# Adjacency loading regrouped into two-chunk units: schedule tables, staging buffers, load thresholds and packing views

A Trainium2 kernel in raw Bass, reviewed for correctness before it was run.

## The reference

~~~python
import numpy as np
import jax
import jax.numpy as jnp
def _softmax(x, axis=-1):
    return jax.nn.softmax(x, axis=axis)
def _gelu(x):
    return jax.nn.gelu(x, approximate=True)
def _silu(x):
    return jax.nn.silu(x)
def _sigmoid(x):
    return jax.nn.sigmoid(x)
def _layernorm(x, axis=-1, eps=1e-05):
    m = jnp.mean(x, axis=axis, keepdims=True)
    v = jnp.var(x, axis=axis, keepdims=True)
    return (x - m) / jnp.sqrt(v + eps)
def _scatter_add(tgt, idx, src, axis=0):
    return tgt.at[idx].add(src)
def _segment_sum(src, seg, n):
    return jax.ops.segment_sum(src, seg, n)
kernel_name = 'mk_adj_resnorm_d2_adj_r2_7cbf16'
def setup_inputs(seed: int=0):
    np.random.seed(seed)
    _w = jnp.asarray
    def _rec_inputs():
        import jax
        import jax.numpy as jnp
        _gk = jax.random.key(seed)
        x = -0.0005207 + 1.001 * jax.random.normal(jax.random.fold_in(_gk, 1), (8192, 128), jnp.float32)
        _a = jax.random.bernoulli(jax.random.fold_in(_gk, 2), 0.000976562, (8192, 8192))
        _a = jnp.logical_or(_a, jnp.swapaxes(_a, -1, -2))
        _a = jnp.logical_or(_a, jnp.eye(8192, dtype=bool))
        adj = _a.astype(jnp.int32)
        return (x, adj)
    x, adj = _rec_inputs()
    def _L0_gnn_setup():
        import jax, jax.numpy as jnp
        import numpy as np
        N = 4096
        IN_F = 128
        OUT_F = 128
        key = jax.random.key(seed)
        k_v, k_adj, k1, k2, k3, kb = jax.random.split(key, 6)
        stdv = 1.0 / np.sqrt(OUT_F)
        V = jax.random.normal(k_v, (N, IN_F), dtype=jnp.float32)
        adj = jax.random.randint(k_adj, (N, N), 0, 4, dtype=jnp.int32)
        w1 = jax.random.uniform(k1, (IN_F, OUT_F), jnp.float32, -stdv, stdv)
        w2 = jax.random.uniform(k2, (IN_F, OUT_F), jnp.float32, -stdv, stdv)
        w3 = jax.random.uniform(k3, (IN_F, OUT_F), jnp.float32, -stdv, stdv)
        bias = jax.random.uniform(kb, (OUT_F,), jnp.float32, -stdv, stdv)
        return {'V': V, 'adj': adj, 'w1': w1, 'w2': w2, 'w3': w3, 'bias': bias}
    _L0_gnn_all = _L0_gnn_setup()
    _L0_gnn_in = {k: v for k, v in _L0_gnn_all.items() if k in ('w1', 'w2', 'w3', 'bias')}
    del _L0_gnn_all
    def _L1_gnn_setup():
        import jax, jax.numpy as jnp
        import numpy as np
        NEG_INF = -9000000000000000.0
        LEAKY_SLOPE = 0.01
        key = jax.random.key(seed)
        ks = jax.random.split(key, 8)
        N, D = (4096, 128)
        X = jax.random.normal(ks[0], (N, D), dtype=jnp.float32)
        adj = jax.random.randint(ks[1], (N, N), 0, 2, dtype=jnp.int32)
        W = jax.random.normal(ks[2], (D, D), dtype=jnp.float32) * (1.0 / np.sqrt(D))
        b = jax.random.normal(ks[3], (D,), dtype=jnp.float32) * 0.01
        we1 = jax.random.normal(ks[4], (D, 1), dtype=jnp.float32) * (1.0 / np.sqrt(D))
        be1 = jax.random.normal(ks[5], (1,), dtype=jnp.float32) * 0.01
        we2 = jax.random.normal(ks[6], (D, 1), dtype=jnp.float32) * (1.0 / np.sqrt(D))
        be2 = jax.random.normal(ks[7], (1,), dtype=jnp.float32) * 0.01
        return {'X': X, 'adj': adj, 'W': W, 'b': b, 'we1': we1, 'be1': be1, 'we2': we2, 'be2': be2}
    _L1_gnn_all = _L1_gnn_setup()
    _L1_gnn_in = {k: v for k, v in _L1_gnn_all.items() if k in ('W', 'b', 'we1', 'be1', 'we2', 'be2')}
    del _L1_gnn_all
    return {'x': x, 'adj': adj, 'L0_gnn_w1': _L0_gnn_in['w1'], 'L0_gnn_w2': _L0_gnn_in['w2'], 'L0_gnn_w3': _L0_gnn_in['w3'], 'L0_gnn_bias': _L0_gnn_in['bias'], 'L1_gnn_W': _L1_gnn_in['W'], 'L1_gnn_b': _L1_gnn_in['b'], 'L1_gnn_we1': _L1_gnn_in['we1'], 'L1_gnn_be1': _L1_gnn_in['be1'], 'L1_gnn_we2': _L1_gnn_in['we2'], 'L1_gnn_be2': _L1_gnn_in['be2']}
def reference(x, adj, L0_gnn_w1, L0_gnn_w2, L0_gnn_w3, L0_gnn_bias, L1_gnn_W, L1_gnn_b, L1_gnn_we1, L1_gnn_be1, L1_gnn_we2, L1_gnn_be2):
    import jax
    import jax.numpy as jnp
    def _L0_gnn_ref(V, adj, w1, w2, w3, bias):
        import jax, jax.numpy as jnp
        import numpy as np
        N = 4096
        IN_F = 128
        OUT_F = 128
        o1 = jnp.matmul((adj == 1).astype(jnp.float32), jnp.matmul(V, w1))
        o2 = jnp.matmul((adj == 2).astype(jnp.float32), jnp.matmul(V, w2))
        o3 = jnp.matmul((adj == 3).astype(jnp.float32), jnp.matmul(V, w3))
        return o1 + o2 + o3 + bias
    def _L1_gnn_ref(X, adj, W, b, we1, be1, we2, be2):
        import jax, jax.numpy as jnp
        import numpy as np
        NEG_INF = -9000000000000000.0
        LEAKY_SLOPE = 0.01
        h = X @ W.T + b
        e1 = h @ we1 + be1
        e2 = h @ we2 + be2
        e = e1 + e2.T
        e = jnp.where(e >= 0, e, LEAKY_SLOPE * e)
        scores = jnp.where(adj > 0, e, NEG_INF)
        attention = jax.nn.softmax(scores, axis=1)
        return attention @ h
    x = _layernorm(x + _L0_gnn_ref(x, adj, L0_gnn_w1, L0_gnn_w2, L0_gnn_w3, L0_gnn_bias), axis=-1)
    x = _layernorm(x + _L1_gnn_ref(x, adj, L1_gnn_W, L1_gnn_b, L1_gnn_we1, L1_gnn_be1, L1_gnn_we2, L1_gnn_be2), axis=-1)
    return x
_drawn_inputs = setup_inputs
def setup_inputs(seed=0):
    import zlib
    import numpy as np
    out = dict(_drawn_inputs(seed))
    spreads = {}
    factors = {'L1_gnn_b': 6.752}
    for name, (base, spread) in spreads.items():
        noise = np.random.default_rng([zlib.crc32(name.encode()), seed]).standard_normal(out[name].shape)
        drawn = base * np.exp(spread * noise) if base else spread * noise
        out[name] = jnp.asarray(drawn.astype(out[name].dtype))
    for name, factor in factors.items():
        out[name] = (out[name] * factor).astype(out[name].dtype)
    return out
~~~

## The kernel before

This version passed the check below.

Parts that the change does not touch are left out, as marked.

~~~python
import math
from contextlib import ExitStack
import concourse.bass as bass
from concourse import mybir
F32, BF16, F16 = mybir.dt.float32, mybir.dt.bfloat16, mybir.dt.float16
U8, I8, U16, U32, I32 = mybir.dt.uint8, mybir.dt.int8, mybir.dt.uint16, mybir.dt.uint32, mybir.dt.int32
F8A, F8B, F8C = mybir.dt.float8e4, mybir.dt.float8e5, mybir.dt.float8e3
ALU = mybir.AluOpType
ACT = mybir.ActivationFunctionType
AX = mybir.AxisListType.X
ds = bass.ds
P = 128
D = 128
NS = 8
RB = 8
SR = RB * P
JC = 8
CC = JC * P
GT = 4
GR = GT * P
NCH = 8
K = NS * NCH
MASK = 0x1010
BIT = (4, 6, 5, 7, 0, 2, 1, 3)
ODD = 0xCCCC
HIGH = 2.0 ** -5
LOW = 64.0
QSC = 16.0
T2MAX = 5.8
SLOPE = 0.01
EPS = 1e-5
NO_EDGE = -9e15
LO = 2048.0
START = 5
EARLY = {
# ... lines 36 to 41 left out
    6: [(12, [0, 1, 2, 3]), (13, [0, 1, 2, 3])],
}
def plan():
    segs, slots, seen = [], [], {}
    for b, part in EARLY.items():
        segs += part
        n = sum(len(c) for _, c in part)
        slots += [NCH * (b + 1) + START + (i * NCH // n if n >= 6 else i) for i in range(n)]
        for g, c in part:
            seen.setdefault(g, set()).update(c)
    for g in range(2 * NS):
        segs.append((g, [c for c in range(NS) if c not in seen.get(g, ())]))
    early = len(slots)
    slots += [max(K + START, slots[-1] + 1) + i for i in range(16 * NS - early)]
    return segs, slots
SEGS, SLOTS = plan()
LOWS = len(SEGS) - 2 * NS
NQ = len(SEGS)
BATCH = [(q, g, c, i == 0, i == len(cols) - 1)
         for q, (g, cols) in enumerate(SEGS) for i, c in enumerate(cols)]
NB = len(BATCH)
END = [max(m for m in range(NB) if BATCH[m][0] == q) for q in range(NQ)]
PRIOR = [max([p for p in range(q) if SEGS[p][0] == SEGS[q][0]], default=None) for q in range(NQ)]
ADDS = [q for q in range(NQ) if PRIOR[q] is not None]
HOME = [k % 4 if k < 28 else (0, 1, 4)[(k - 28) % 3] if k < 54 else k % 2 for k in range(K)]
LAST = [max([p for p in range(k) if HOME[p] == HOME[k]], default=None) for k in range(K)]
FILL = [HOME[:k + 1].count(HOME[k]) for k in range(K)]
ASK = [max(-1 if p is None else p for p in LAST[:k + 1]) for k in range(K)]
GUEST = {n: max(k for k in range(K) if HOME[k] == n) for n in (2, 3, 4)}
AFTER = 9
AGAIN = (K, K + 1, K + 2)
ROOM = max(m for m in range(NB) if SLOTS[m] <= K + START) + 3
GATE = [m % 2 if m < ROOM else (2, (ROOM - 2) % 2, (ROOM - 1) % 2)[(m - ROOM) % 3] for m in range(NB)]
HELD = [max([p for p in range(m) if GATE[p] == GATE[m]], default=None) for m in range(NB)]
NSLOT = SLOTS[-1] + 1
assert NB == 128
def at(k):
    return [m for m in range(NB) if SLOTS[m] == k]
def ended(m):
    return [q for q in range(NQ) if END[q] == m]
def build(nc, x, adj, w1, w2, w3, bias, W, b, we1, be1, we2, be2, out):
    N = x.shape[0]
    JB = N // P
    assert N == NS * SR
    with ExitStack() as ctx:
        def sb(name, shape, dt):
            return ctx.enter_context(nc.sbuf_tensor(name, shape, dt))
        def sem(name):
            return ctx.enter_context(nc.semaphore(name))
        x1_dram = nc.dram_tensor("x1_scratch", (N, D), F32).ap()
        e1_dram = nc.dram_tensor("e1_scratch", (NS, RB, P), F32).ap()
        e2_dram = nc.dram_tensor("e2_scratch", (JB, P), F32).ap()
        part_dram = nc.dram_tensor("part_scratch", (2 * NS, P, GR), F32).ap()
        E_raw = sb("edges", [P, NS * JB * P], U8)
        tab_raw = sb("tables", [P, NS * 4 * JC * D], F16)
        in_raw = sb("adj_in", [P, 4 * 4 * CC], U8)
        seen = sb("seen", [P, 2 * CC], U16)
        pk = sb("packed", [P, CC], U8)
        pkb = sb("packed_bf16", [P, CC], BF16)
        U0 = sb("edge_masks", [P, 2 * JC * GR], U8)
        UP = sb("pos_masks", [P, 2 * JC * GR], U8)
        GN = sb("neg_masks", [P, 2 * JC * GR], U8)
# ... lines 104 to 107 left out
        ac = sb("a_c_rows", [P, 2, GR], F32)
        tab = tab_raw[:, :].rearrange("p (c k j d) -> p c k j d", c=NS, k=4, j=JC)
        v_hl = tab_raw[:, 4 * 4 * JC * D:].rearrange("p (k j d) -> p k j d", k=2, j=JB)
        x_in = E_raw[:, 4 * JB * P:].bitcast(F32).rearrange("p (j d) -> p j d", d=D)
        yT8 = yT[:, :, :].rearrange("p h (t d) -> p (h t) d", d=D)
        xr = [in_raw[:, 4096 * n:4096 * (n + 1)].bitcast(F32).rearrange("p (t d) -> p t d", d=D) for n in range(3)]
        xr_b = in_raw[:, 3 * 4096:].bitcast(F32).rearrange("p (t d) -> p t d", d=D)
        num = in_raw[:, 0:4 * GT * (D + 1)].bitcast(F32).rearrange("p (t d) -> p t d", d=D + 1)
        v2_0, v2_1, ob0, ob1 = [in_raw[:, 4096 + 2048 * n:4096 + 2048 * (n + 1)].bitcast(F32)
                                .rearrange("p (t d) -> p t d", d=D) for n in range(4)]
        v2, out_sb = [v2_0, v2_1], [ob0, ob1]
# ... lines 119 to 136 left out
        h_col = sb("h_col", [P, 1], F32)
        cols = sb("cols", [P, 6, JB], F32)
        e1c, t2, bq, dq, t2n, t2c = [cols[:, n, :] for n in range(6)]
        e1T = sb("e1_turned", [RB, P], F32)
# ... lines 141 to 150 left out
        flag = sb("flag", [P, 1], I32)
        h_sb = E_raw[:, 0:JB * D * 4].bitcast(F32).rearrange("p (j c) -> p j c", c=D)
        g_v = tab_raw[:, 0:JB * 2 * D].rearrange("p (j c) -> p j c", c=2 * D)
        score = E_raw[:, JB * D * 4:].bitcast(F32)
        e2_row = tab_raw[:, JB * 2 * D:].bitcast(F32)
        adj_row = in_raw[:, :].bitcast(BF16)
        g_adj = UP[:, 0:4096].bitcast(BF16).rearrange("p (t c) -> p t c", t=GT)
        g_adjT = GN[:, 0:4096].bitcast(BF16).rearrange("p (n c) -> p n c", n=2)
        w_sb = [w1_sb] + [GN[:, 4096 + 512 * n:4096 + 512 * (n + 1)].bitcast(F32) for n in range(2)]
        g_xg, y_tmp = xg[:, 0:GT, :], xg[:, GT:, :]
        yT_sb, v_sb = yT8[:, 0:GT, :], yT8[:, GT:, :]
        x1_sb, x1T_sb = X1[:, 0:GT, :], X1[:, GT:, :]
        prob_T = U0[:, 0:2048].bitcast(F32).rearrange("p (t c) -> p t c", t=GT)
        x1_tile, v_tile, out_tile = [U0[:, 2048 + 512 * n:2048 + 512 * (n + 1)].bitcast(F32) for n in range(3)]
        e2_T = U0[0:JB, 3584:4096].bitcast(F32)
        tile_col = U0[:, 4096:4096 + 32].bitcast(F32)
        stats, mv = st2, mv2
        var, sd, rs = var2, sd2, rs2
        e12 = cols[:, 0:2, :]
        tt, lt = cols[:, 2, :], cols[:, 3, :]
        ps = ctx.enter_context(nc.psum_tensor("ps", [P, 8, GR], F32))
        psT = ps[:, 2, :].bitcast(BF16)
        o_bank = ps[:, 3, :].rearrange("p (t c) -> p t c", t=GT)
        def z_bank(q, k):
            return ps[:, 4 + 2 * (q % 2) + k, :]
        def pr(f, t):
            n = (t % 2) * (D + 1)
            return ps[:, 2 * (f % 2) + t // 2, n:n + D + 1]
        E0, E1 = ps[:, 6, :], ps[:, 7, :]
        E0t, E1t = [e.rearrange("p (t c) -> p t c", t=GT) for e in (E0, E1)]
        y_high, y_low = ps[:, 4, :], ps[:, 5, :]
        y_high_t, y_low_t = [y.rearrange("p (t c) -> p t c", t=GT) for y in (y_high, y_low)]
        homes = [in_raw[:, 0:8192], in_raw[:, 8192:16384],
                 tab_raw[:, 2 * 4 * JC * D:3 * 4 * JC * D].bitcast(U8),
                 tab_raw[:, 3 * 4 * JC * D:4 * 4 * JC * D].bitcast(U8),
                 E_raw[:, (NS - 1) * JB * P:]]
        gate_bufs = [GN[:, 0:4096], GN[:, 4096:8192],
                     yT[:, :, :].rearrange("p h i -> p (h i)").bitcast(U8)]
        def half(k, h):
            return homes[HOME[k]][:, 4096 * h:4096 * (h + 1)]
        def bits_of(S, c):
            n = (S * JB + c * JC) * P
            return E_raw[:, n:n + CC]
        def sems(*names):
            return [sem(n) for n in names]
        s_x, s_w, s_ident, s_const, s_spread, s_less = sems(
            "x_in", "weights_in", "identities", "constants", "spread", "W_less_ready")
        s_setup, s_setc = sems("setup_products", "setup_copied")
        s_vh, s_vr, s_vl = sems("x_high", "x_rest", "x_low")
        s_adj = [sem(f"adj_in_{n}") for n in range(5)]
        s_seen, s_p1, s_p2, s_pk, s_conv, s_turn, s_evac, s_u0, s_l0 = sems(
            "seen", "packed_4", "packed_2", "packed_1", "packed_converted", "packed_turned", "edges_ready",
            "edge_masks_ready", "layer0_multiplied")
        s_y, s_xg, s_xb, s_o, s_v, s_st, s_mv, s_var, s_sd, s_rs, s_nm, s_x1 = sems(
            "y_ready", "xg_in", "xb_ready", "o_ready", "v_ready", "stats_ready", "mean_ready", "var_ready",
            "sd_ready", "rs_ready", "minus_mean_ready", "x1_ready")
        s_x1st, s_pe, s_er, s_e1c, s_e1T, s_e1Tc, s_e1st, s_bd = sems(
            "x1_stored", "e_products", "e_sums", "e1_ready", "e1_turned", "e1_turned_copied", "e1_stored", "b_d_ready")
        s_one, s_pt, s_hi, s_lo, s_hp, s_ha = sems(
            "ones_column", "table_products", "table_high", "tables_ready", "h_part", "h_rows_added")
        s_half = sem("packed_4_half")
        s_t2c = sem("t2_bounded")
        s_one2, s_pt2 = sems("ones_column_again", "table_products_again")
        s_xr = [sem(f"x1_again_{n}") for n in range(3)]
# ... lines 215 to 236 left out
        wide_names = ("e2_turned", "e2_copied", "e2_stored", "e2_row_in", "adj_in", "penalty", "score", "leaky",
                      "masked", "max", "max_negated", "exp", "sum", "turned", "copied", "product", "x1_in", "v",
                      "stats", "mean", "var", "sd", "scale", "out", "stored")
        wd = {name: sem("wide_" + name) for name in wide_names}
        W_ALL = 16 * 9
        def ge(eng, s, value):
            if value > 0:
                eng.wait_ge(s, value)
        def block_rows(a, S):
            return a[S * SR:(S + 1) * SR, :].rearrange("(p t) f -> p t f", t=RB)
        def group_rows(a, g):
            return block_rows(a, g // 2)[:, GT * (g % 2):GT * (g % 2 + 1), :]
        def all_stored(e):
            for n in range(2):
                e.wait_ge(s_store[n], 16 * NS)
        def tails(k):
            return [(S, k - 8 * (S + 1)) for S in range(NS) if 0 <= k - 8 * (S + 1) < 8]
        G, NC2 = N // GR, N // GR
        MASKS = [(1.0, w_sb[0]), (2.0, w_sb[1]), (3.0, w_sb[2])]
        NM = len(MASKS)
        def flagged(e):
            e.wait_ge(s_flag, 1)
            return e.If(e.value_load(flag[0:1, 0:1], min_val=0, max_val=1) > 0)
        blk = ctx.enter_context(nc.Block())
        @blk.sync
        def _(e):
            xt = x.rearrange("(j p) f -> p j f", p=P)
            row = lambda a: a.rearrange("(a n) -> a n", a=1).broadcast_to([P, a.shape[0]])
            def x_piece(v):
                e.dma_start(x_in[:, v * JC:(v + 1) * JC, :], block_rows(x, v)).then_inc(s_x, 16)
            def xg_load(S):
                e.dma_start(xg[:, :, :], block_rows(x, S)).then_inc(s_xg, 16)
            x_piece(0)
            for dst, src in [(w1_sb, w1), (W_sb, W), (biases[:, 0:D], row(bias)),
                             (biases[:, 2 * D:2 * D + 1], row(be1)), (biases[:, 2 * D + 1:2 * D + 2], row(be2)),
                             (b_col[:, :], b.rearrange("(p a) -> p a", a=1)), (we[:, 0:1], we1), (we[:, 1:2], we2),
                             (biases[:, D:2 * D], row(b))]:
                e.dma_start(dst, src).then_inc(s_w, 16)
            for v in range(1, NCH):
                e.wait_ge(s_x, 16 * v)
                if v > 1:
                    e.wait_ge(s_adj[HOME[v - 2]], 32 * FILL[v - 2])
                x_piece(v)
            xg_load(0)
            def tail(S):
                e.wait_ge(s_x1, S + 1)
                e.dma_start(block_rows(x1_dram, S), X1[:, :, :]).then_inc(s_x1st, 16)
                e.wait_ge(s_e1Tc, S + 1)
                e.dma_start(e1_dram[S], e1T[:, :]).then_inc(s_e1st, 16)
            def next_rows(S):
                e.wait_ge(s_er, S + 1)
                ge(e, s_lo, min(S + 1, 4))
                xg_load(S + 1)
            def row_of(q):
                g = SEGS[q][0]
                if q >= 2:
                    e.wait_ge(s_gate, END[q - 2] + 1)
                    e.wait_ge(s_min, q - 1)
                e.wait_ge(s_e1st, 16 * (g // 2 + 1))
                e.dma_start(e1row[:, q % 2, :],
                            e1_dram[g // 2:g // 2 + 1, GT * (g % 2):GT * (g % 2 + 1), :]
                            .rearrange("a t p -> a (t p)").broadcast_to([P, GR])).then_inc(s_row[q % 2], 16)
            def part_store(q):
                e.wait_ge(s_ev, q + 1)
                e.dma_start(part_dram[SEGS[q][0]], ac[:, 0, :]).then_inc(s_pst, 16)
            def part_load(q):
                if PRIOR[q] is None:
                    return
                n = ADDS.index(q)
                if n >= 2:
# ... lines 307 to 309 left out
            def x1_load(f):
                if f < 2:
                    e.wait_ge(s_l0, 2 * K)
                else:
                    e.wait_ge(s_v2, f - 1)
                e.wait_ge(s_x1st, 16 * (f // 2 + 1))
# ... lines 316 to 319 left out
            def x1_again(n):
                e.wait_ge(s_pk, K)
                e.wait_ge(s_x1st, 16 * (n + 5))
                e.dma_start(xr[n], block_rows(x1_dram, n + 4)).then_inc(s_xr[n], 16)
            q = 0
            for S in range(NS - 1):
                tail(S)
                for n in range(len(EARLY[S])):
                    row_of(q)
                    if n == 0:
# ... lines 330 to 348 left out
            with flagged(e):
# ... lines 350 to 352 left out
                S = general
                def g_xload(g):
                    e.dma_start(g_xg, x[ds(g * GR, GR), :].rearrange("(t p) f -> p t f", p=P)).then_inc(S["xg_in"], 16)
                def turn_of(g):
                    e.wait_ge(S["x1_ready"], g + 1)
                    e.dma_start(x1_dram[ds(g * GR, GR), :].rearrange("(t p) f -> p t f", p=P), x1_sb)\
                        .then_inc(S["x1_stored"], 16)
                    e.wait_ge(S["x1_stored"], 16 * (g + 1))
                g_xload(0)
                with e.Fori(0, G - 1) as g:
                    turn_of(g)
                    g_xload(g + 1)
                turn_of(G - 1)
                e.wait_ge(wd["e2_copied"], 1)
                e.dma_start(e2_dram, e2_T).then_inc(wd["e2_stored"], 16)
                e.wait_ge(wd["e2_stored"], 16)
                e.dma_start(e2_row, e2_dram.rearrange("(a j) p -> a (j p)", a=1).broadcast_to([P, N]))\
                    .then_inc(wd["e2_row_in"], 16)
                e.sem_inc(wd["stored"], 16)
                with e.Fori(0, JB) as i:
                    e.wait_ge(wd["stored"], 16 * (i + 1))
                    e.dma_start(x1_tile, x1_dram[ds(i * P, P), :]).then_inc(wd["x1_in"], 16)
                    e.wait_ge(wd["out"], i + 1)
                    e.dma_start(out[ds(i * P, P), :], out_tile).then_inc(wd["stored"], 16)
                e.wait_ge(wd["stored"], 16 * (JB + 1))
        @blk.gpsimd
        def _(e):
            def load(k, h):
                S, c = divmod(k, NCH)
                if LAST[k] is None:
                    if HOME[k] == 4:
                        e.wait_ge(s_vl, NCH)
                elif h:
                    e.wait_ge(s_p1, LAST[k] + 1)
                else:
                    e.wait_ge(s_pk, LAST[k] + 1)
                e.dma_start(half(k, h).bitcast(F8C).rearrange("p (b c) -> p b c", b=GT),
                            block_rows(adj, S)[:, GT * h:GT * (h + 1), c * CC:(c + 1) * CC])\
                    .then_inc(s_adj[HOME[k]], 16)
            def loads(k):
                for n in range(K):
                    if ASK[n] == k:
                        for h in range(2):
                            load(n, h)
            loads(-1)
            e.memset(idf, 0.0).then_inc(s_ident, 1)
            e.memset(idb[:, :], 0.0).then_inc(s_ident, 1)
            e.wait_ge(s_ident, 2)
            for m in (idb[:, :], idf):
                e.affine_select(out=m, in_=m, compare_op=ALU.not_equal, fill=1.0, base=0,
                                pattern=[[-1, P]], channel_multiplier=1).then_inc(s_ident, 1)
            def ones_column(S):
                e.wait_ge(s_x1st, 16 * (S + 1))
                e.wait_ge(s_er, S + 1)
                e.memset(X1[:, :, D - 1:D], 1.0).then_inc(s_one, 1)
            def factor(t, S):
                return t[:, JC * S:JC * (S + 1)].unsqueeze(2).broadcast_to([P, RB, D])
            def table_products_again(n):
                e.wait_ge(s_xr[n], 16)
                ge(e, s_lo, 4 + n)
                e.memset(xr[n][:, :, D - 1:D], 1.0).then_inc(s_one2, 1)
                e.wait_ge(s_one2, n + 1)
                e.tensor_tensor(xr_b, xr[n], factor(bq, n + 4), ALU.mult).then_inc(s_pt2, 1)
                e.wait_ge(s_pt2, 2 * n + 1)
                e.tensor_tensor(xr[n], xr[n], factor(dq, n + 4), ALU.mult).then_inc(s_pt2, 1)
            for k in range(K + 6):
                for n, slot in enumerate(AGAIN):
                    if k == slot:
                        table_products_again(n)
# ... lines 422 to 425 left out
            e.wait_ge(s_top, 1)
            e.partition_all_reduce(tops[:, :], top[:, :], P, bass.bass_isa.ReduceOp.max).then_inc(s_all, 1)
            with flagged(e):
                all_stored(e)
                with e.Fori(0, G) as g:
                    e.wait_ge(general["xg_in"], 16 * (g + 1))
                    e.tensor_tensor(g_xg, g_xg, biases[:, 0:D].unsqueeze(1).broadcast_to([P, GT, D]), ALU.add)\
                        .then_inc(general["xb_ready"], 1)
                    for m in range(NM):
                        with e.Fori(0, NC2) as c:
                            e.wait_ge(g_turn, 2 * ((g * NM + m) * NC2 + c) + 2)
                            e.dma_start(g_adj, adj[ds(g * GR, GR), ds(c * GR, GR)]
                                        .rearrange("(t p) c -> p t c", p=P)).then_inc(g_in, 16)
                with e.Fori(0, JB) as i:
                    e.wait_ge(wd["stored"], 16 * (i + 1))
                    e.dma_start(adj_row, adj[ds(i * P, P), :]).then_inc(wd["adj_in"], 16)
        @blk.vector
        def _(e):
            e.memset(seen[:, :], 0).then_inc(s_seen, 1)
            e.memset(ln_q[:, :], math.log(QSC))
            e.memset(onesq, 1.0).then_inc(s_const, 1)
            e.memset(hacc, 0.0).then_inc(s_const, 1)
            def split_rest(v):
                sl = slice(v * JC, (v + 1) * JC)
                e.wait_ge(s_vh, v + 1)
                e.tensor_tensor(x_in[:, sl, :], x_in[:, sl, :], v_hl[:, 0, sl, :], ALU.subtract).then_inc(s_vr, 1)
            def check_and_pack(k):
                e.wait_ge(s_adj[HOME[k]], 32 * FILL[k])
                a8, b8 = half(k, 0), half(k, 1)
                a, bb = a8.bitcast(U32), b8.bitcast(U32)
                w = CC // 4
                e.scalar_tensor_tensor(a, bb, 4, a, ALU.logical_shift_right, ALU.bitwise_or).then_inc(s_p1, 1)
                e.wait_ge(s_p1, k + 1)
                e.wait_ge(s_seen, k + 1)
                e.tensor_tensor(seen[:, :], seen[:, :], a8.bitcast(U16), ALU.bitwise_or).then_inc(s_seen, 1)
                e.wait_ge(s_seen, k + 2)
                low2 = a8[:, 0:2 * CC].bitcast(U16)
                e.tensor_scalar(low2, low2, 0x1111, None, ALU.bitwise_and).then_inc(s_half, 1)
                e.wait_ge(s_half, k + 1)
                e.scalar_tensor_tensor(a[:, 0:2 * w], a[:, 2 * w:], 0x22222222, a[:, 0:2 * w],
                                       ALU.bitwise_and, ALU.bitwise_or).then_inc(s_p2, 1)
                e.wait_ge(s_p2, k + 1)
                ge(e, s_conv, k)
                e.scalar_tensor_tensor(pk[:, :].bitcast(U32), a[:, w:2 * w], 2, a[:, 0:w],
                                       ALU.logical_shift_left, ALU.bitwise_or).then_inc(s_pk, 1)
            def spread(dst, src, h):
                src = src.bitcast(U16).rearrange("p (j i) -> p j i", j=JC)
                dst = dst.bitcast(U16).rearrange("p (j n i) -> p j n i", j=JC, n=GT)
                for n in range(GT):
                    by = 4 - BIT[4 * h + n]
                    shift = ALU.logical_shift_left if by >= 0 else ALU.logical_shift_right
                    ins = e.tensor_scalar(dst[:, :, n, :], src, abs(by), MASK, shift, ALU.bitwise_and)
                return ins
            def edge_masks(k, h):
                e.wait_ge(s_evac, k + 1)
                ge(e, s_l0, 2 * (k - 1) + h + 1)
                spread(U0[:, 4096 * h:4096 * (h + 1)], bits_of(k // NCH, k % NCH), h).then_inc(s_u0, 1)
            def masks(m):
                q, g, c, _, _ = BATCH[m]
                ge(e, s_bat, m - 1)
                u, n = UP[:, 4096 * (m % 2):4096 * (m % 2 + 1)], gate_bufs[GATE[m]]
                spread(u, bits_of(g // 2, c), g % 2).then_inc(s_unp, 1)
                u, n = u.bitcast(U16), n.bitcast(U16)
                e.wait_ge(s_unp, m + 1)
                e.wait_ge(s_gate, m + 1)
                e.tensor_tensor(n, u, n, ALU.bitwise_and).then_inc(s_neg, 1)
                e.wait_ge(s_neg, m + 1)
                e.tensor_tensor(u, u, n, ALU.bitwise_xor).then_inc(s_pos, 1)
# ... lines 494 to 503 left out
            def statistics(S):
# ... lines 505 to 512 left out
                e.wait_ge(s_mv, S + 1)
                e.tensor_scalar(var0[:, :], mv0[:, :, 1], EPS, None, ALU.add).then_inc(s_var, 1)
            def rs_of(S):
                e.wait_ge(s_sd, S + 1)
# ... lines 517 to 519 left out
            def e_sums(S):
                sl = slice(JC * S, JC * (S + 1))
                e.wait_ge(s_x1, S + 1)
                e.wait_ge(s_setc, 1)
                for n, dst in enumerate((yT8, xg[:, :, :])):
                    e.tensor_tensor(dst, X1[:, :, :], u_b[:, n, :].unsqueeze(1).broadcast_to([P, RB, D]),
                                    ALU.mult).then_inc(s_pe, 1)
# ... lines 527 to 531 left out
                e.wait_ge(s_e1c, 2 * S + 1)
                e.tensor_scalar(e1c[:, sl], e1c[:, sl], c_sum[:, :], None, ALU.add).then_inc(s_e1c, 1)
                e.wait_ge(s_er, S + 1)
                e.tensor_scalar(t2c[:, sl], t2[:, sl], T2MAX, -T2MAX, ALU.min, ALU.max).then_inc(s_t2c, 1)
            def rows_sum(S):
                e.wait_ge(s_one, S + 1)
# ... lines 538 to 547 left out
            def exponents(q):
                if q:
                    if q - 1 < LOWS:
                        e.wait_ge(s_pst, 16 * q)
                    else:
                        e.wait_ge(s_proj, q - LOWS)
                e.wait_ge(s_row[q % 2], 16 * (q // 2 + 1))
                for n, by in enumerate((1.0 - SLOPE, SLOPE - 1.0)):
                    ins = e.tensor_scalar(ac[:, n, :], e1row[:, q % 2, :], by, 0.0, ALU.mult, ALU.min)
                ins.then_inc(s_min, 1)
            def collect(q):
# ... lines 559 to 563 left out
                e.wait_ge(s_z, q + 1)
                if PRIOR[q] is not None:
                    n = ADDS.index(q)
                    e.tensor_tensor(ac[:, 0, :], ac[:, 0, :], ac[:, 1, :], ALU.add).then_inc(s_zs, 1)
                    e.wait_ge(s_zs, n + 1)
                    e.wait_ge(s_pld[n % 2], 16 * (n // 2 + 1))
                    e.tensor_tensor(ac[:, 0, :], ac[:, 0, :], part_in[n % 2], ALU.add).then_inc(s_ev, 1)
                else:
                    e.tensor_tensor(ac[:, 0, :], ac[:, 0, :], ac[:, 1, :], ALU.add).then_inc(s_ev, 1)
            def quotients(f):
# ... lines 574 to 577 left out
                for h in range(2):
                    den = ps[:, 2 * (f % 2) + h, 0:2 * (D + 1)].rearrange("p (t c) -> p t c", c=D + 1)[:, :, D]
                    ins = e.tensor_scalar(zr[:, 2 * h:2 * h + 2], den, 0.0, None, ALU.is_equal)
                ins.then_inc(s_zr, 1)
                e.wait_ge(s_zr, f + 1)
# ... lines 583 to 595 left out
            def statistics2(f):
# ... lines 597 to 604 left out
                e.wait_ge(s_mv2, f + 1)
                e.tensor_scalar(var2[:, :], mv2[:, :, 1], EPS, None, ALU.add).then_inc(s_var2, 1)
            def rs2_of(f):
                e.wait_ge(s_sd2, f + 1)
# ... lines 609 to 624 left out
            def weights_spread():
                e.wait_ge(s_w, W_ALL)
                e.wait_ge(s_const, 1)
                e.tensor_scalar(sq1, onesq, we[:, 0:1], None, ALU.mult)
                e.tensor_scalar(sq2, onesq, we[:, 1:2], None, ALU.mult)
                e.tensor_scalar(b_sq, onesq, b_col[:, :], None, ALU.mult).then_inc(s_spread, 1)
                e.tensor_scalar(Wd, W_sb, W_sb[:, D - 1:D], None, ALU.subtract).then_inc(s_less, 1)
                e.wait_ge(s_less, 1)
                e.tensor_copy(Wd[:, D - 1:D], b_col[:, :]).then_inc(s_less, 1)
# ... lines 634 to 644 left out
            def h_sum():
                e.wait_ge(s_hc, 1)
                e.tensor_copy(h_col[:, :], ps[:, 3, 0:1]).then_inc(s_hcc, 1)
                e.wait_ge(s_hcc, 1)
                e.tensor_scalar(hsq, onesq, h_col[:, :], None, ALU.mult).then_inc(s_hsq, 1)
            def h_sum_copied():
                e.wait_ge(s_hw, 1)
                e.tensor_copy(hsumW[:, :], ps[:, 3, 0:D + 1]).then_inc(s_hwc, 1)
            def bounds():
                e.wait_ge(s_seen, K + 1)
                e.tensor_scalar(seen[:, :], seen[:, :], ODD, None, ALU.bitwise_and).then_inc(s_odd, 1)
                e.wait_ge(s_er, NS)
                e.tensor_scalar(t2n, t2, -1.0, None, ALU.mult).then_inc(s_neg2, 1)
                e.memset(top[:, 3:4], 0.0)
                e.reduce_max(top[:, 1:2], t2, AX)
                e.wait_ge(s_neg2, 1)
                e.reduce_max(top[:, 2:3], t2n, AX)
                e.wait_ge(s_odd, 1)
                e.reduce_max(top[:, 0:1], seen[:, :], AX).then_inc(s_top, 1)
            def flag_of():
                e.wait_ge(s_all, 1)
                e.tensor_scalar(fl[:, 0:1], tops[:, 0:1], 1.0, None, ALU.is_ge).then_inc(s_flp, 1)
                e.tensor_tensor(fl[:, 1:2], tops[:, 1:2], tops[:, 2:3], ALU.max).then_inc(s_flp, 1)
                e.wait_ge(s_flp, 2)
                e.scalar_tensor_tensor(flag[:, :], fl[:, 1:2], T2MAX, fl[:, 0:1], ALU.is_gt, ALU.max)\
                    .then_inc(s_flag, 1)
            for k in range(NSLOT):
# ... lines 672 to 677 left out
                for S, off in tails(k):
                    if off == 5 and (S < 4 or S == NS - 1):
                        low(S, yT8, xg[:, :, :])
                for n, slot in enumerate(AGAIN):
                    if k == slot + 2:
                        low(4 + n, xr_b, xr[n])
# ... lines 684 to 723 left out
            with flagged(e):
                all_stored(e)
                S = general
                e.wait_ge(g_vh, 1)
                e.tensor_tensor(h_sb, h_sb, g_v[:, :, 0:D], ALU.subtract).then_inc(g_vr, 1)
                def dve_y(n):
                    e.tensor_scalar(y_tmp, y_low_t, 1.0 / LO, None, ALU.mult).then_inc(S["y_half"], 1)
                    e.wait_ge(S["y_half"], n + 1)
                    e.tensor_tensor(yT_sb, y_high_t, y_tmp, ALU.add).then_inc(S["y_ready"], 1)
                def dve_v(n, g, first_product, final_product):
                    e.wait_ge(S["o_ready"], n + 1)
                    if first_product:
                        e.wait_ge(S["xb_ready"], g + 1)
                    else:
                        e.wait_ge(S["v_ready"], n)
                    e.tensor_tensor(v_sb, E1t, g_xg if first_product else v_sb, ALU.add).then_inc(S["v_ready"], 1)
                    if final_product:
                        e.wait_ge(S["v_ready"], n + 1)
# ... lines 742 to 749 left out
                        e.wait_ge(S["mean_ready"], g + 1)
                        e.tensor_scalar(var[:, :], mv[:, :, 1], EPS, None, ALU.add).then_inc(S["var_ready"], 1)
                def dve_x1(g):
                    e.wait_ge(S["sd_ready"], g + 1)
# ... lines 754 to 768 left out
                with e.Fori(0, G) as g:
                    for m, (value, w) in enumerate(MASKS):
                        with e.Fori(0, NC2) as c:
                            k = (g * NM + m) * NC2 + c
                            e.wait_ge(g_in, 16 * (k + 1))
                            e.tensor_scalar(g_adj, g_adj, value, None, ALU.is_equal).then_inc(g_mask, 1)
                        n = g * NM + m
                        e.wait_ge(g_mul, (n + 1) * NC2)
# ... lines 777 to 786 left out
                e.wait_ge(wd["e2_stored"], 16)
                with e.Fori(0, JB) as i:
                    e.wait_ge(wd["adj_in"], 16 * (i + 1))
                    e.tensor_scalar(adj_row, adj_row, 0.0, NO_EDGE, ALU.is_le, ALU.mult).then_inc(wd["penalty"], 1)
                    e.wait_ge(wd["score"], i + 1)
                    e.scalar_tensor_tensor(score, score, SLOPE, score, ALU.mult, ALU.max)\
                        .then_inc(wd["leaky"], 1)
                    e.wait_ge(wd["penalty"], i + 1)
                    e.wait_ge(wd["leaky"], i + 1)
                    e.tensor_tensor(score, score, adj_row, ALU.add).then_inc(wd["masked"], 1)
                    e.wait_ge(wd["masked"], i + 1)
                    e.reduce_max(mx, score, AX).then_inc(wd["max"], 1)
                    e.wait_ge(wd["max"], i + 1)
                    e.tensor_scalar(nm, mx, -1.0, None, ALU.mult).then_inc(wd["max_negated"], 1)
                    e.wait_ge(wd["exp"], i + 1)
                    e.reduce_sum(den, score, AX).then_inc(wd["sum"], 1)
                    e.wait_ge(wd["sum"], i + 1)
                    e.reciprocal(rden, den).then_inc(wd["scale"], 1)
                    e.wait_ge(wd["scale"], 2 * i + 1)
# ... lines 806 to 813 left out
                    e.wait_ge(wd["mean"], i + 1)
                    e.tensor_scalar(w_var, mv[:, 0, 1:2], EPS, None, ALU.add).then_inc(wd["var"], 1)
                    e.wait_ge(wd["sd"], i + 1)
                    e.reciprocal(w_rs, w_sd).then_inc(wd["scale"], 1)
# ... lines 818 to 822 left out
        def _(e):
# ... lines 824 to 831 left out
            def convert(k):
                e.wait_ge(s_pk, k + 1)
                ge(e, s_turn, k)
                e.activation(pkb[:, :].rearrange("p (j q) -> p j q", j=JC),
                             pk[:, :].rearrange("p (q j) -> p j q", j=JC), ACT.Copy).then_inc(s_conv, 1)
            def edges_of(k):
                e.wait_ge(s_turn, k + 1)
                if k >= 4 * NCH:
                    e.wait_ge(s_vl, NCH)
                if k >= (NS - 1) * NCH:
                    e.wait_ge(s_pk, GUEST[4] + 1)
                e.activation(bits_of(k // NCH, k % NCH), psT, ACT.Copy).then_inc(s_evac, 1)
            def gates(m):
# ... lines 845 to 849 left out
                e.wait_ge(s_row[q % 2], 16 * (q // 2 + 1))
                e.wait_ge(s_er, max(c, g // 2) + 1)
                for j in range(JC):
                    n = GR * j
# ... lines 854 to 891 left out
            def high(S, pb, pd):
                for k, src in ((0, pb), (2, pd)):
# ... lines 894 to 897 left out
                    if S in GUEST:
                        e.wait_ge(s_pk, GUEST[S] + 1)
                    e.activation(tab[:, S, k], src, ACT.Copy).then_inc(s_hi, 1)
            def a_c(q):
# ... lines 902 to 965 left out
            with flagged(e):
                all_stored(e)
                S = general
# ... lines 969 to 985 left out
                e.wait_ge(wd["e2_turned"], 2)
                e.activation(e2_T, E0[0:JB, 0:P], ACT.Copy).then_inc(wd["e2_copied"], 1)
                e.wait_ge(wd["e2_row_in"], 16)
                with e.Fori(0, JB) as i:
# ... lines 990 to 999 left out
        def _(e):
# ... lines 1001 to 1111 left out
            with flagged(e):
                all_stored(e)
                S = general
# ... lines 1115 to 1161 left out
                e.wait_ge(wd["e2_turned"], 1)
                e.transpose(E0[0:JB, 0:P], lt, idf).then_inc(wd["e2_turned"], 1)
                e.wait_ge(wd["e2_copied"], 1)
                e.sem_inc(wd["copied"], 1)
# ... lines 1166 to 1178 left out
_INS = ["x", "adj", "L0_gnn_w1", "L0_gnn_w2", "L0_gnn_w3", "L0_gnn_bias", "L1_gnn_W", "L1_gnn_b",
        "L1_gnn_we1", "L1_gnn_be1", "L1_gnn_we2", "L1_gnn_be2"]
def kernel(**inputs):
# ... lines 1182 to 1186 left out
    for name in _INS:
        a = np.ascontiguousarray(inputs[name])
        arrays[name] = a
        args.append(nc.dram_tensor(name, a.shape, mybir.dt.from_np(a.dtype), kind="ExternalInput").ap())
    out = nc.dram_tensor("out", inputs["x"].shape, F32, kind="ExternalOutput").ap()
# ... lines 1192 to 1194 left out
~~~

## The change

For the first 28 chunks, the change loads the adjacency matrix in pairs of neighbouring column chunks. Each DMA row then covers 2048 columns instead of 1024, and there are fewer, larger transfers. The four 8 KiB staging homes become two 16 KiB twin buffers, in `in_raw` and in the guest part of `tab_raw`. Chunks 0 and 1 stay separate so that work can start early. From chunk 28 on, the old rotation over homes 0, 1 and 4 is kept, and packing works on three-dimensional views of a half.

~~~diff
--- before.py
+++ after.py
@@ -62,13 +62,25 @@
 NB = len(BATCH)
 END = [max(m for m in range(NB) if BATCH[m][0] == q) for q in range(NQ)]
 PRIOR = [max([p for p in range(q) if SEGS[p][0] == SEGS[q][0]], default=None) for q in range(NQ)]
 ADDS = [q for q in range(NQ) if PRIOR[q] is not None]
-HOME = [k % 4 if k < 28 else (0, 1, 4)[(k - 28) % 3] if k < 54 else k % 2 for k in range(K)]
-LAST = [max([p for p in range(k) if HOME[p] == HOME[k]], default=None) for k in range(K)]
-FILL = [HOME[:k + 1].count(HOME[k]) for k in range(K)]
-ASK = [max(-1 if p is None else p for p in LAST[:k + 1]) for k in range(K)]
-GUEST = {n: max(k for k in range(K) if HOME[k] == n) for n in (2, 3, 4)}
+TWIN = 28
+UNITS = [(0,), (1,)] + [(k, k + 1) for k in range(2, TWIN, 2)] + [(k,) for k in range(TWIN, K)]
+HOME = [2 * (k // 2 % 2) if k < TWIN else (0, 1, 4)[(k - TWIN) % 3] if k < 54 else k % 2 for k in range(K)]
+def held(n):
+    k = UNITS[n][0]
+    if 2 <= k < TWIN:
+        return k - 3 if k >= 4 else None
+    if k < TWIN + 2:
+        return TWIN - 3 if k >= TWIN else None
+    return max([p for p in range(TWIN, k) if HOME[p] == HOME[k]], default=None)
+LAST = [held(n) for n in range(len(UNITS))]
+ASK = [max(-1 if p is None else p for p in LAST[:n + 1]) for n in range(len(UNITS))]
+FILL = [0] * K
+for n, unit in enumerate(UNITS):
+    for k in unit:
+        FILL[k] = 2 * sum(HOME[u[0]] == HOME[k] for u in UNITS[:n + 1])
+GUEST = {2: TWIN - 1, 3: TWIN - 1, 4: max(k for k in range(K) if HOME[k] == 4)}
 AFTER = 9
 AGAIN = (K, K + 1, K + 2)
 ROOM = max(m for m in range(NB) if SLOTS[m] <= K + START) + 3
 GATE = [m % 2 if m < ROOM else (2, (ROOM - 2) % 2, (ROOM - 1) % 2)[(m - ROOM) % 3] for m in range(NB)]
@@ -179,16 +191,22 @@
         E0, E1 = ps[:, 6, :], ps[:, 7, :]
         E0t, E1t = [e.rearrange("p (t c) -> p t c", t=GT) for e in (E0, E1)]
         y_high, y_low = ps[:, 4, :], ps[:, 5, :]
         y_high_t, y_low_t = [y.rearrange("p (t c) -> p t c", t=GT) for y in (y_high, y_low)]
-        homes = [in_raw[:, 0:8192], in_raw[:, 8192:16384],
-                 tab_raw[:, 2 * 4 * JC * D:3 * 4 * JC * D].bitcast(U8),
-                 tab_raw[:, 3 * 4 * JC * D:4 * 4 * JC * D].bitcast(U8),
-                 E_raw[:, (NS - 1) * JB * P:]]
+        twins = [in_raw, tab_raw[:, 2 * 4 * JC * D:4 * 4 * JC * D].bitcast(U8)]
+        homes = {0: in_raw[:, 0:8192], 1: in_raw[:, 8192:16384], 4: E_raw[:, (NS - 1) * JB * P:]}
         gate_bufs = [GN[:, 0:4096], GN[:, 4096:8192],
                      yT[:, :, :].rearrange("p h i -> p (h i)").bitcast(U8)]
+        def half_of(unit, h):
+            k = unit[0]
+            if k < TWIN:
+                rows = twins[HOME[k] // 2][:, 8192 * h:8192 * (h + 1)].rearrange("p (b c) -> p b c", b=GT)
+                return rows if len(unit) == 2 else rows[:, :, (k % 2) * CC:(k % 2 + 1) * CC]
+            return homes[HOME[k]][:, 4096 * h:4096 * (h + 1)].rearrange("p (b c) -> p b c", b=GT)
         def half(k, h):
-            return homes[HOME[k]][:, 4096 * h:4096 * (h + 1)]
+            if k < TWIN:
+                return half_of((k - k % 2, k), h)[:, :, (k % 2) * CC:(k % 2 + 1) * CC]
+            return half_of((k,), h)
         def bits_of(S, c):
             n = (S * JB + c * JC) * P
             return E_raw[:, n:n + CC]
         def sems(*names):
@@ -274,9 +292,9 @@
                 e.dma_start(dst, src).then_inc(s_w, 16)
             for v in range(1, NCH):
                 e.wait_ge(s_x, 16 * v)
                 if v > 1:
-                    e.wait_ge(s_adj[HOME[v - 2]], 32 * FILL[v - 2])
+                    e.wait_ge(s_adj[HOME[v - 2]], 16 * FILL[v - 2])
                 x_piece(v)
             xg_load(0)
             def tail(S):
                 e.wait_ge(s_x1, S + 1)
@@ -376,22 +394,23 @@
                     e.dma_start(out[ds(i * P, P), :], out_tile).then_inc(wd["stored"], 16)
                 e.wait_ge(wd["stored"], 16 * (JB + 1))
         @blk.gpsimd
         def _(e):
-            def load(k, h):
+            def load(n, h):
+                k = UNITS[n][0]
                 S, c = divmod(k, NCH)
-                if LAST[k] is None:
+                if LAST[n] is None:
                     if HOME[k] == 4:
                         e.wait_ge(s_vl, NCH)
                 elif h:
-                    e.wait_ge(s_p1, LAST[k] + 1)
+                    e.wait_ge(s_p1, LAST[n] + 1)
                 else:
-                    e.wait_ge(s_pk, LAST[k] + 1)
-                e.dma_start(half(k, h).bitcast(F8C).rearrange("p (b c) -> p b c", b=GT),
-                            block_rows(adj, S)[:, GT * h:GT * (h + 1), c * CC:(c + 1) * CC])\
+                    e.wait_ge(s_pk, LAST[n] + 1)
+                e.dma_start(half_of(UNITS[n], h).bitcast(F8C),
+                            block_rows(adj, S)[:, GT * h:GT * (h + 1), c * CC:(c + len(UNITS[n])) * CC])\
                     .then_inc(s_adj[HOME[k]], 16)
             def loads(k):
-                for n in range(K):
+                for n in range(len(UNITS)):
                     if ASK[n] == k:
                         for h in range(2):
                             load(n, h)
             loads(-1)
@@ -449,25 +468,25 @@
                 sl = slice(v * JC, (v + 1) * JC)
                 e.wait_ge(s_vh, v + 1)
                 e.tensor_tensor(x_in[:, sl, :], x_in[:, sl, :], v_hl[:, 0, sl, :], ALU.subtract).then_inc(s_vr, 1)
             def check_and_pack(k):
-                e.wait_ge(s_adj[HOME[k]], 32 * FILL[k])
+                e.wait_ge(s_adj[HOME[k]], 16 * FILL[k])
                 a8, b8 = half(k, 0), half(k, 1)
                 a, bb = a8.bitcast(U32), b8.bitcast(U32)
-                w = CC // 4
                 e.scalar_tensor_tensor(a, bb, 4, a, ALU.logical_shift_right, ALU.bitwise_or).then_inc(s_p1, 1)
                 e.wait_ge(s_p1, k + 1)
                 e.wait_ge(s_seen, k + 1)
-                e.tensor_tensor(seen[:, :], seen[:, :], a8.bitcast(U16), ALU.bitwise_or).then_inc(s_seen, 1)
+                all_seen = seen[:, :].rearrange("p (b c) -> p b c", b=GT)
+                e.tensor_tensor(all_seen, all_seen, a8.bitcast(U16), ALU.bitwise_or).then_inc(s_seen, 1)
                 e.wait_ge(s_seen, k + 2)
-                low2 = a8[:, 0:2 * CC].bitcast(U16)
+                low2 = a8[:, 0:2, :].bitcast(U16)
                 e.tensor_scalar(low2, low2, 0x1111, None, ALU.bitwise_and).then_inc(s_half, 1)
                 e.wait_ge(s_half, k + 1)
-                e.scalar_tensor_tensor(a[:, 0:2 * w], a[:, 2 * w:], 0x22222222, a[:, 0:2 * w],
+                e.scalar_tensor_tensor(a[:, 0:2, :], a[:, 2:4, :], 0x22222222, a[:, 0:2, :],
                                        ALU.bitwise_and, ALU.bitwise_or).then_inc(s_p2, 1)
                 e.wait_ge(s_p2, k + 1)
                 ge(e, s_conv, k)
-                e.scalar_tensor_tensor(pk[:, :].bitcast(U32), a[:, w:2 * w], 2, a[:, 0:w],
+                e.scalar_tensor_tensor(pk[:, :].bitcast(U32), a[:, 1, :], 2, a[:, 0, :],
                                        ALU.logical_shift_left, ALU.bitwise_or).then_inc(s_pk, 1)
             def spread(dst, src, h):
                 src = src.bitcast(U16).rearrange("p (j i) -> p j i", j=JC)
                 dst = dst.bitcast(U16).rearrange("p (j n i) -> p j n i", j=JC, n=GT)
~~~

## The check

The check is the build for the chip, then a run in the instruction-level simulator with its race detector on. The run must end, and the outputs must be finite and agree with the reference within bounds. The ways it can end:

A. it passes
B. a data race: two accesses to the same memory (SBUF, PSUM or DRAM) that nothing orders, a PSUM bank conflict among them
C. a semaphore race: a wait that different increments can meet, or an increment or clear that is not ordered with a wait and can change what the wait sees
D. deadlock or hang: instructions wait on each other for ever, whether the build finds the cycle, the simulator stops, or the run times out
E. NaN or inf turns up in an output or on the way
F. wrong values: finite, but they differ from the reference by more than the check allows
G. a read of memory that was never written or still holds another tile's data, or an access out of bounds
H. the build refuses the kernel: no space, an operand or instruction that the hardware rules do not allow, or a check of the builder such as low-precision accumulation
I. the chip stops the program with an error

## The review, before the run

**Tables.** `UNITS` is (0), (1), (2,3) … (26,27), then 36 singles, 51 units in all. Pairs start on even k and NCH is 8, so no pair crosses a row block. `HOME` gives 0,0,2,2,0,0,2,2 … up to k=27, then the old pattern.

**Reuse of the buffers.**
- Pair (4,5) has `LAST` = 1 and waits `s_pk` ≥ 2. Pair (6,7) waits for chunk 3, and (26,27) waits for 23. Each is the last chunk of the previous holder.
- Chunks 28 and 29 both wait for 25, the last holder of `in_raw`.
- Chunk 28's h=1 half goes to `in_raw[:, 4096:8192]`. That is rows 2 and 3 of the old twin's h=0 half, so the `s_p1` wait alone would be too weak. `load(n, 0)` has already waited `s_pk` ≥ 26 on the same engine, so it is safe.
- Chunk 30 on home 4 still waits `s_vl`. Chunk 31 waits for 28, and 54 waits for 52.
- `GUEST` for S=2 and 3 is now 27, since both tables lie under the one twin. The table writes come at slots 29 and 37, so waiting for chunk 27 closes no visible cycle.

**Views.** A twin half is [P,4,2048], and a chunk's view is [P,4,1024] with row step 2048. `bitcast(U32)` gives [P,4,256] at aligned offsets. `all_seen` is [P,4,512], matching `a8.bitcast(U16)`. `a[:, 0:2, :]`, `a[:, 2:4, :]` and `a[:, 1, :]` select the same rows as the old flat slices, so values should be unchanged. The remaining build risk is a bitcast of a strided view.

**Progress.** After `loads(k)`, chunks up to k+3 or k+4 have been requested (up to k+5 at k = 25). The tail from chunk 54 ran with only k+2 and passed. `x_piece(6)` now needs chunk 1 packed rather than chunk 0, which is still far behind its use. A hang is unlikely.

**Load semaphores.** `FILL` is 2 for chunk 0, 4 for chunk 1, 2 for (2,3), 6 for (4,5) and 4 for (6,7). At 16 per half these totals agree with the increments, since each unit adds 32. Totals are not enough; the question is which transfers are in flight together.

- For every later unit, the previous fill of that home was waited for and packed before the next is issued. Only the two halves of one unit can then contribute to its threshold.
- Units 0 and 1 are the exception. Both have `LAST` None and `HOME` 0, so `loads(-1)` issues both with no wait between them. Four DMAs are outstanding on `s_adj[0]`, together worth 64.
- `check_and_pack(0)` then runs `e.wait_ge(s_adj[HOME[k]], 16 * FILL[k])` with value 32. Unit 0's first half and unit 1's first half can meet it, as can a mix of partial engine counts, while unit 0's second half is still landing. The sync engine's `x_piece(2)` has the same wait at 32.

The Trainium skill's DMA page says two DMAs in flight sharing one semaphore let an intermediate threshold pass early, and that one queue does not order completions. The old code put chunks 0 to 3 on four separate semaphores. The rest of the kernel keeps the same discipline: `s_xr` has three semaphores, `s_row` is chosen by `q % 2`, `x_piece` waits `s_x` before each new load, and `s_w` is only waited for in full.

The bytes of units 0 and 1 are disjoint, so their writes do not conflict. The fault is the ambiguous wait, which a race detector should report even when the simulated order happens to be kind. It could instead be reported as DVE reading chunk 0 against its DMA. It would pass only if the detector takes one queue's completions as ordered.

The least trusted place is the wait for 32 on `s_adj[0]` with units 0 and 1 both in flight.

A 0.16, B 0.12, C 0.63, D 0.03, E 0.005, F 0.02, G 0.01, H 0.02, I 0.005.

Forecast: C

## The result

The version failed with a semaphore race.

~~~text
SemaphoreRace: DVE (I-922) waits for semaphore $111 adj_in_0 >= 32, which can be met by Pool (I-523) (incremented it to 16), Pool (I-524) (incremented it to 32) and also by Pool (I-525) (incremented it to 48), Pool (I-526) (incremented it to 64): on hardware the wait may pass after either.
~~~

## The repair

A later version passed the same check. Against the failing version:

~~~diff
--- before.py
+++ after.py
@@ -69,22 +69,23 @@
 def held(n):
     k = UNITS[n][0]
     if 2 <= k < TWIN:
         return k - 3 if k >= 4 else None
     if k < TWIN + 2:
         return TWIN - 3 if k >= TWIN else None
     return max([p for p in range(TWIN, k) if HOME[p] == HOME[k]], default=None)
 LAST = [held(n) for n in range(len(UNITS))]
 ASK = [max(-1 if p is None else p for p in LAST[:n + 1]) for n in range(len(UNITS))]
+SIGNAL = [1 if k == 1 else HOME[k] for k in range(K)]
 FILL = [0] * K
 for n, unit in enumerate(UNITS):
     for k in unit:
-        FILL[k] = 2 * sum(HOME[u[0]] == HOME[k] for u in UNITS[:n + 1])
+        FILL[k] = 2 * sum(SIGNAL[u[0]] == SIGNAL[k] for u in UNITS[:n + 1])
 GUEST = {2: TWIN - 1, 3: TWIN - 1, 4: max(k for k in range(K) if HOME[k] == 4)}
 AFTER = 9
 AGAIN = (K, K + 1, K + 2)
 ROOM = max(m for m in range(NB) if SLOTS[m] <= K + START) + 3
 GATE = [m % 2 if m < ROOM else (2, (ROOM - 2) % 2, (ROOM - 1) % 2)[(m - ROOM) % 3] for m in range(NB)]
 HELD = [max([p for p in range(m) if GATE[p] == GATE[m]], default=None) for m in range(NB)]
 NSLOT = SLOTS[-1] + 1
 assert NB == 128
 def at(k):
@@ -287,19 +288,19 @@
             x_piece(0)
             for dst, src in [(w1_sb, w1), (W_sb, W), (biases[:, 0:D], row(bias)),
                              (biases[:, 2 * D:2 * D + 1], row(be1)), (biases[:, 2 * D + 1:2 * D + 2], row(be2)),
                              (b_col[:, :], b.rearrange("(p a) -> p a", a=1)), (we[:, 0:1], we1), (we[:, 1:2], we2),
                              (biases[:, D:2 * D], row(b))]:
                 e.dma_start(dst, src).then_inc(s_w, 16)
             for v in range(1, NCH):
                 e.wait_ge(s_x, 16 * v)
                 if v > 1:
-                    e.wait_ge(s_adj[HOME[v - 2]], 16 * FILL[v - 2])
+                    e.wait_ge(s_adj[SIGNAL[v - 2]], 16 * FILL[v - 2])
                 x_piece(v)
             xg_load(0)
             def tail(S):
                 e.wait_ge(s_x1, S + 1)
                 e.dma_start(block_rows(x1_dram, S), X1[:, :, :]).then_inc(s_x1st, 16)
                 e.wait_ge(s_e1Tc, S + 1)
                 e.dma_start(e1_dram[S], e1T[:, :]).then_inc(s_e1st, 16)
             def next_rows(S):
                 e.wait_ge(s_er, S + 1)
@@ -401,19 +402,19 @@
                 if LAST[n] is None:
                     if HOME[k] == 4:
                         e.wait_ge(s_vl, NCH)
                 elif h:
                     e.wait_ge(s_p1, LAST[n] + 1)
                 else:
                     e.wait_ge(s_pk, LAST[n] + 1)
                 e.dma_start(half_of(UNITS[n], h).bitcast(F8C),
                             block_rows(adj, S)[:, GT * h:GT * (h + 1), c * CC:(c + len(UNITS[n])) * CC])\
-                    .then_inc(s_adj[HOME[k]], 16)
+                    .then_inc(s_adj[SIGNAL[k]], 16)
             def loads(k):
                 for n in range(len(UNITS)):
                     if ASK[n] == k:
                         for h in range(2):
                             load(n, h)
             loads(-1)
             e.memset(idf, 0.0).then_inc(s_ident, 1)
             e.memset(idb[:, :], 0.0).then_inc(s_ident, 1)
             e.wait_ge(s_ident, 2)
@@ -463,19 +464,19 @@
             e.memset(seen[:, :], 0).then_inc(s_seen, 1)
             e.memset(ln_q[:, :], math.log(QSC))
             e.memset(onesq, 1.0).then_inc(s_const, 1)
             e.memset(hacc, 0.0).then_inc(s_const, 1)
             def split_rest(v):
                 sl = slice(v * JC, (v + 1) * JC)
                 e.wait_ge(s_vh, v + 1)
                 e.tensor_tensor(x_in[:, sl, :], x_in[:, sl, :], v_hl[:, 0, sl, :], ALU.subtract).then_inc(s_vr, 1)
             def check_and_pack(k):
-                e.wait_ge(s_adj[HOME[k]], 16 * FILL[k])
+                e.wait_ge(s_adj[SIGNAL[k]], 16 * FILL[k])
                 a8, b8 = half(k, 0), half(k, 1)
                 a, bb = a8.bitcast(U32), b8.bitcast(U32)
                 e.scalar_tensor_tensor(a, bb, 4, a, ALU.logical_shift_right, ALU.bitwise_or).then_inc(s_p1, 1)
                 e.wait_ge(s_p1, k + 1)
                 e.wait_ge(s_seen, k + 1)
                 all_seen = seen[:, :].rearrange("p (b c) -> p b c", b=GT)
                 e.tensor_tensor(all_seen, all_seen, a8.bitcast(U16), ALU.bitwise_or).then_inc(s_seen, 1)
                 e.wait_ge(s_seen, k + 2)
                 low2 = a8[:, 0:2, :].bitcast(U16)
~~~

## Which parts matter

Each of these was run through the same check:

- only the part of the repair at lines 78 to 78 (from `FILL = [0] * K`) of the failing version: failed with a semaphore race, as before
- the repair without its part at lines 81 to 81 (from `FILL[k] = 2 * sum(HOME[u[0]] == HOME[k] for u in UNITS[:n + 1])`) of the failing version: deadlocked ("DeadlockException: Deadlock detected! / simulate(): machine quiescent with 6 timeline(s) still parked — deadlock: /   core 0 I-5386: parked on SemWait { wait: SyncWait { sync_type: semaphore, id: 119, ant_name: Some("packed_1"), wait_mode: sem_ge_imm, wait_value: Some(2), wait_reg: None }, receive_overhead_ns: 4 }")
- the repair without its part at lines 296 to 296 (from `e.wait_ge(s_adj[HOME[v - 2]], 16 * FILL[v - 2])`) of the failing version: passed the check
- the repair without its part at lines 410 to 410 (from `.then_inc(s_adj[HOME[k]], 16)`) of the failing version: failed with a semaphore race, as before
- the repair without its part at lines 472 to 472 (from `e.wait_ge(s_adj[HOME[k]], 16 * FILL[k])`) of the failing version: failed with a data race ("RaceCondition: Single-core race (core 0) / READ(adj_in) without proper synchronization with prior op WRITE(adj_in) that updates adj_in_1 to 32, but this READ only waited on adj_in_1 >= 0. The prior op is SDMA packets on SWDGE queue 0 (qPoolDynamic) engines 0,1,2,3,4,5,6,7,8,9,10,11,12,13,14,15 (#3 on engine 0). / Prior Instruction I-526 :  PL DMACopy out=[dt.float8e3@adj_in_set+9216:[[16384, 128], [2048, 4], [1, 1024]]] in=[dt.int32@adj_set+33792:[[65536, 128], [8192, 4], [1, 1024]]] queue=qPoolDynamic mode=Copy oob_is_err=True cce_op=AluOpType.bypass si")

## Why

**The fault.** Two lines produce it together. `UNITS` begins with the single units (0,) and (1,), and `HOME` gives both the value 0. `held(n)` returns None for both, so `ASK` is -1 for each, and `loads(-1)` issues their four half-loads with no wait between them. All four end in `.then_inc(s_adj[HOME[k]], 16)`, that is, on `s_adj[0]`. In order they bring it to 16, 32, 48 and 64.

The Vector engine then runs `check_and_pack(0)`. `FILL[0]` is 2, so `e.wait_ge(s_adj[HOME[k]], 16 * FILL[k])` waits for 32. That total is right only if the first two loads finish before the other two contribute. Nothing orders them. This is the message: I-523 and I-524 are unit 0's halves, I-525 and I-526 are unit 1's, and the checker holds that increments of either pair may meet the 32.

Chunk 1's own wait, for 64, was sound. It needs all four loads, and the next load on `s_adj[0]`, pair (4,5), first waits for `s_pk` >= 2. The sync engine's wait for v = 2 has the same threshold of 32 on the same semaphore. The tool stopped at the Vector engine's wait.

In the old kernel chunks 0 to 3 had four homes, hence four semaphores. The change still lets one number, `HOME`, choose both the buffer and the semaphore, while two chunks now share a buffer with both loads in flight.

**The repair.** `SIGNAL` equals `HOME` except that chunk 1 signals on `s_adj[1]`, which is otherwise unused until chunk 29. Chunk 29's loads wait for `s_pk` >= 26, long after chunk 1's wait. Now 32 on `s_adj[0]` can come only from unit 0, and 32 on `s_adj[1]` only from unit 1. This is a cure: each wait now proves that its own bytes have landed.

The runs of parts show what each line does:

- The definition of `SIGNAL` alone changes nothing: the semaphore race stays.
- Without the increment line, chunk 1 still adds to `s_adj[0]`, and the race stays.
- Without the `FILL` line the kernel deadlocks. `FILL[1]` stays 4. Pool issues unit 1 in `loads(-1)`, which gives `s_adj[1]` 32. Later, `check_and_pack(1)` waits there for 64. The next increments would come from chunk 29, whose loads wait for `s_pk` >= 26, which the stopped Vector engine must supply. The printed wait on `packed_1` for 2 is a wait for chunk 1 to be packed.
- Without the line in `check_and_pack`, chunk 1 waits for 32 on `s_adj[0]`, which chunk 0 has already met. The read then has no wait on `adj_in_1`, and a data race follows. The write named, at offset 9216 with a row step of 2048, is chunk 1's second half.
- Without the line in the sync engine's loop the version passes, so it is not needed. Only v = 3 differs: it would wait for chunk 0's count instead of chunk 1's. `x_piece(3)` writes `x_in[:, 24:32, :]`, which lies outside every staging buffer (home 4 lies under pieces 6 and 7), so this wait orders nothing the check needs.

The essential lines are therefore the `SIGNAL` table with its three uses in `FILL`, the increment and the Vector wait. The pairing, the three-dimensional views, `GUEST` and `LAST` are unchanged by the repair and pass with it.

**Not settled.** The deadlock message does not say which engine I-5386 belongs to. Waiting for unit 0 before issuing unit 1 should also remove the ambiguity (not run).

## On a chip

It could do harm on a chip: the Trainium skill's DMA page says the 16 engines finish independently, and it reports stale data on trn2 when two DMAs in flight share a semaphore. For example, eight engines with three completions each and eight with one make 32 while the second half of chunk 0 is still landing on the slower eight, so chunk 0 could be packed from stale bytes. No chip run of this kernel is shown.

## The review in hindsight

The forecast was right. What decided it was refusing to stop at totals that matched ("Totals are not enough; the question is which transfers are in flight together"). It then found the only two units that share a semaphore with no wait between them and compared the threshold of 32 with the 64 outstanding. It also named the sync engine's identical wait and the four separate semaphores of the old code.

One example is too strong for hardware. The review says "Unit 0's first half and unit 1's first half can meet it". By the Trainium skill's DMA page, an engine's increment lands only after that engine's earlier writes. All 16 engines cannot then report unit 1's first half while unit 0's second half is still unfinished on them. The mix of partial engine counts, which the review gives next, is the case that can happen. The checker reports the wait either way.

## What to carry to other kernels

When a change merges buffers, check separately which semaphore each transfer signals. A table that picked both buffer and semaphore may now put two loads in flight on one counter. For every wait below the total outstanding, list all increments that may already have been issued: if another set can reach the threshold, the wait does not prove that its own transfer has landed. When the semaphore assignment changes, move increments, data-guarding waits and threshold counts together; here, leaving out one of these gave a semaphore race, a data race or a deadlock.
